# A change to a kernel

A Trainium2 kernel in raw Bass. Each change is traced through the code before it is run; then its result is given, and at the end why.

## The inputs

From the reference program:

~~~python
kernel_name = 'mk_seq_preln_d1_jaxref_r2_58f5d5'
~~~

The reference program's inputs, by name, type and shape:

~~~text
L0_attn_hidden_states: float32 [4, 1024, 1024]
L0_attn_Wq: float32 [1024, 1024]
L0_attn_bq: float32 [1024]
L0_attn_Wk: float32 [1024, 1024]
L0_attn_bk: float32 [1024]
L0_attn_Wv: float32 [1024, 1024]
L0_attn_bv: float32 [1024]
L0_ffn_weight: float32 [1024, 1024]
L0_ffn_scale_weight: float32 [1024]
L0_ffn_bias: float32 [1024]
~~~

## The kernel

This version passes the check below. Parts that the changes do not touch are left out, as marked.

~~~python
from contextlib import ExitStack
import concourse.bass as bass
from concourse import mybir
F32 = mybir.dt.float32
F32R = mybir.dt.float32r
U32 = mybir.dt.uint32
ALU = mybir.AluOpType
ACT = mybir.ActivationFunctionType
AX = mybir.AxisListType
P = 128
BATCH, SEQ, HID, HEADS = 4, 1024, 1024, 16
HD = HID // HEADS
PAIRS = HEADS // 2
KC = HID // P
TILES = SEQ // P
HALF = 512
BLK = 128
STEPS = SEQ // (2 * BLK)
TOPK = 64
EPS = 1e-5
SLICES = 3 * PAIRS
BUFS = SLICES // 2
EVENTS = STEPS + 1
MISC = 4
ROUNDS = BATCH + 1
NEWTON = 3
ROOT_GUESS = 0x5F3759DF
GUESS_LINKS = 5
LN_LINKS = GUESS_LINKS + 3 * NEWTON
SKIP = float(1 << 20)
# ... lines 31 to 36 stand in the diff
HALF_PAIRS = PAIRS // 2
def build(nc, rows_in, cols_in, wstream, bq, bk, bv, scale_ffn, bias_ffn, out):
    q_rows = nc.dram_tensor("q_rows", (SEQ * HEADS, HD), F32, kind="Internal").ap()
    ctx_rows = nc.dram_tensor("ctx_rows", (ROWS, HD), F32, kind="Internal").ap()
    stat_rows = nc.dram_tensor("stat_rows", (BATCH, 2, SEQ), F32, kind="Internal").ap()
    idx_dram = nc.dram_tensor("idx_dram", (BATCH, 2 * HEADS * TOPK), U32, kind="Internal").ap()
    q_tiles = q_rows.rearrange("(t p h) d -> p t (h d)", p=P, h=HEADS)
    ctx_tiles = ctx_rows.rearrange("(t p h) d -> p t (h d)", p=P, h=HEADS)
    out_tiles = out.rearrange("n (t p) c -> (n t) p c", p=P)
    with ExitStack() as ctx:
# ... lines 47 to 49 left out
        def sem(name):
            return ctx.enter_context(nc.semaphore(name))
        xT_hi, xT_lo = sb("xT_hi", [P, KC, SEQ], F32R), sb("xT_lo", [P, KC, SEQ], F32R)
        q_store = sb("q_store", [P, PAIRS, SEQ])
        w_raw = [sb(f"w_raw{b}", [P, KC * P]) for b in range(2)]
        w_hi = [sb(f"w_hi{b}", [P, KC * P], F32R) for b in range(2)]
        w_lo = [sb(f"w_lo{b}", [P, KC * P], F32R) for b in range(2)]
        qT_cur = sb("qT_cur", [P, SEQ])
        q_nat = sb("q_nat", [P, TILES, P])
# ... lines 59 to 65 left out
        x_buf, x_norm = sb("x_buf", [P, 2, HID]), sb("x_norm", [P, 2, HID])
        ident = sb("ident", [P, P])
        bq_c, bk_c, bv_c = sb("bq_c", [P, PAIRS]), sb("bk_c", [P, PAIRS]), sb("bv_c", [P, PAIRS])
        bias_b = sb("bias_b", [P, HID])
# ... lines 70 to 89 left out
        neg_max = sb("neg_max", [P, 4 * EVENTS])
        row_sum, row_inv = sb("row_sum", [P, 4 * EVENTS]), sb("row_inv", [P, 4 * EVENTS])
# ... lines 92 to 94 left out
        g_sum = sb("g_sum", [P, HD])
        g_ctx = sb("g_ctx", [P, PAIRS, HD])
# ... lines 97 to 102 stand in the diff
        pv = ctx.enter_context(nc.psum_tensor("pv", [P, 512], F32))
        misc = ctx.enter_context(nc.psum_tensor("misc", [P, 512], F32))
        score4 = score[:, :].rearrange("p (g k) -> p g k", g=4)
        const_in = sem("const_in"); bias_in = sem("bias_in"); ident_zero = sem("ident_zero"); ident_set = sem("ident_set")
# ... lines 107 to 109 left out
        w_split = [sem(f"w_split{b}") for b in range(2)]
# ... lines 111 to 116 left out
        xT_hi_set = sem("xT_hi_set"); xT_set = sem("xT_set")
        lin_in = [sem(f"lin_in{b}") for b in range(2)]
        ln_set = sem("ln_set"); lin_turned = sem("lin_turned"); lin_hi_set = sem("lin_hi_set"); lin_set = sem("lin_set")
        proj_done = [sem(f"proj_done{h}") for h in range(2)]
        proj_free = [sem(f"proj_free{h}") for h in range(2)]
# ... lines 122 to 125 left out
        q_stored = [sem(f"q_stored{h}") for h in range(2)]
# ... lines 127 to 132 left out
        p_turned = sem("p_turned"); pT_hi_set = sem("pT_hi_set"); pT_set = sem("pT_set")
# ... lines 134 to 138 left out
        ctx_set = sem("ctx_set")
        ctx_stored = [sem(f"ctx_stored{b}") for b in range(2)]
# ... lines 141 to 146 stand in the diff
            return lo, hi, lo - (i * BLK - BLK // 2)
        def groups(s):
# ... lines 149 to 152 left out
            return [(None, 0, 256)]
        def tile_tokens(j):
# ... lines 155 to 160 stand in the diff
        HI_AT = {(6, 4): (0, 1, 2, 3), (6, 5): (4, 5, 6, 7), (7, 0): (0, 1, 2, 3), (7, 1): (4, 5, 6, 7)}
        def column(k):
            return x_buf[:, 1, :] if k == KC - 1 else q_store[:, k, :]
        X_COUNT = 2 * TILES
        score_banks = [score[:, h * 512:h * 512 + 512] for h in range(2)]
        proj_banks, turn_banks = [proj[:, h, :] for h in range(2)], [turn[:, h * 512:h * 512 + 512] for h in range(2)]
# ... lines 167 to 171 left out
        def _(sp):
            for b in range(2):
                sp.sem_inc(q_stored[b], 16)
                sp.sem_inc(o_stored[b], 16)
# ... lines 176 to 204 left out
            def load_last_column(n, following):
                if following:
                    sp.wait_ge(rows_seen, n * TILES + TILES)
                    apart(sp)
                sp.dma_start(x_buf[:, 1, :], cols_in[n * KC + 2 * KC - 1]).then_inc(last_col_in, 16)
# ... lines 210 to 215 left out
            def spread_stats(n):
# ... lines 217 to 220 left out
                for i, dst in enumerate((mean_b, rstd_b)):
                    sp.dma_start(dst, stat_rows[n, i].partition_broadcast(P)).then_inc(stat_in, 16)
# ... lines 223 to 228 stand in the diff
                    sp.dma_start(w_raw[0][:, :], next_slices[0]).then_inc(raw_in[0], 16)
                if hp == HALF_PAIRS:
                    if following:
# ... lines 232 to 238 stand in the diff
                    sp.dma_start(w_raw[1][:, :], next_slices[1]).then_inc(raw_in[1], 16)
                store_ctx(n, hp, 2)
                if hp == HALF_PAIRS - 1 and following:
                    save_stats(n)
                store_ctx(n, hp, 3)
            def batch(n, following):
                sp.wait_ge(xT_set, n * X_COUNT + X_COUNT)
# ... lines 246 to 248 left out
                for i in range(PAIRS):
                    for h in range(2):
# ... lines 251 to 253 left out
                        sp.dma_start(q_tiles[:, 4 * h:4 * h + 4, i * P:i * P + P],
                                     q_nat[:, 4 * h:4 * h + 4, :]).then_inc(q_stored[h], 16)
# ... lines 256 to 258 left out
                for hp in range(PAIRS):
# ... lines 260 to 268 left out
                    if hp == 2:
                        load_last_column(n, following)
            for i in range(2):
                load_slice(0, i)
            sp.dma_start(bias_b[:, :], bias_ffn.partition_broadcast(P)).then_inc(bias_in, 16)
            for i in range(2, 4):
                load_slice(0, i)
# ... lines 276 to 301 stand in the diff
                pool.sem_inc(w_split[b], 1)
                pool.sem_inc(ctx_stored[b], 16)
            pool.sem_inc(ctx_set, STEPS)
            pool.memset(ident[:, :], 0.0).then_inc(ident_zero, 1)
            pool.wait_ge(ident_zero, 1)
            pool.affine_select(out=ident[:, :], in_=ident[:, :], compare_op=ALU.not_equal, fill=1.0, base=0,
# ... lines 308 to 311 left out
            def split(n, i, b, count, bank=None, done=None):
                pool.wait_ge(raw_in[b], 16 * count + 16)
                if bank is not None:
                    pool.wait_ge(proj_done[bank], done)
                apart(pool)
                pool.tensor_copy(w_hi[b][:, :], w_raw[b][:, :]).then_inc(w_hi_set, 1)
# ... lines 318 to 330 left out
            def normalise(n, hp, s):
                u = n * PAIRS + hp
                pool.wait_ge(inv_set, u * EVENTS + s + 1)
                pool.wait_ge(pv_free, u * EVENTS + s + 2)
                pool.wait_ge(ctx_stored[s % 2], u * (16 * STEPS // 2) + 16 * (s // 2) + 16)
                pool.tensor_tensor(ctx_out[:, s % 2].rearrange("p b h d -> p h b d"),
                                   pv_sum[:, s % 2].rearrange("p (h b) d -> p h b d", h=2),
                                   row_inv[:, 4 * s:4 * s + 4].rearrange("p (h b) -> p h b", h=2).unsqueeze(3)
                                   .broadcast_to([P, 2, 2, HD]),
                                   ALU.mult).then_inc(ctx_set, 1)
# ... lines 341 to 354 left out
            def gather(n, half):
                pool.wait_ge(idx_cols_in, n * 128 + 64 * half + 64)
                if half == 0:
                    for h in range(2):
                        pool.wait_ge(q_stored[h], n * (16 * PAIRS) + 16 * PAIRS + 16)
# ... lines 360 to 364 left out
            def unit(n, hp, key=True, value=True, second_half=False):
# ... lines 366 to 372 left out
                for s in range(STEPS - 1):
                    normalise(n, hp, s)
# ... lines 375 to 380 stand in the diff
                store_rows(n, 0)
                split_even(n, PAIRS + 2)
# ... lines 383 to 385 left out
                with pool.Fori(0, HALF_PAIRS) as hp:
                    unit(n, hp)
# ... lines 388 to 393 stand in the diff
                for b in range(2):
                    pool.wait_ge(ctx_stored[b], (n + 1) * (16 * PAIRS * STEPS // 2) + 16)
                pool.wait_ge(g_set, n * PAIRS + PAIRS)
                apart(pool)
                for hp in range(PAIRS):
                    pool.indirect_dma_start(ctx_rows, bass.IndirectOffsetOnAxis(ap=idx_cols[:, 1, hp:hp + 1], axis=0),
                                            g_ctx[:, hp, :], None, bounds_check=ROWS - 1, oob_is_err=False
                                            ).then_inc(scattered, 16)
                pool.wait_ge(scattered, (n + 1) * (16 * PAIRS))
            for b in range(2):
                split(0, b, b, 0)
            split_even(0, 2)
            split_by_half(0, 3)
# ... lines 407 to 419 stand in the diff
        @block.tensor
        def _(pe):
            pe.wait_ge(ident_set, 1)
            pe.wait_ge(edge_zero, 1)
            def project(b, half, bank, part):
                terms = [(w, x, k) for w, x in ((w_hi, xT_hi), (w_lo, xT_hi), (w_hi, xT_lo)) for k in range(KC)]
                for m in range(12 * part, 12 * part + 12):
                    w, x, k = terms[m]
                    mm = pe.matmul(proj[:, bank, :], w[b][:, k * P:k * P + P], x[:, k, half * HALF:half * HALF + HALF],
                                   start=(m == 0), stop=(m == 23), skip_group_check=True)
                return mm
            def project_half(n, i, half, parts=(0, 1)):
                b = i % 2
                for part in parts:
# ... lines 434 to 437 left out
                    mm = project(b, half, half, part)
                    if part == 1:
                        mm.then_inc(proj_done[half], 1)
            def project_pair(first, count, b, half, part):
                if part == 0:
                    if half == 0:
                        pe.wait_ge(w_split[b], count + 2)
                    pe.wait_ge(proj_free[b], first + half + 1)
                mm = project(b, half, b, part)
                if part == 1:
                    mm.then_inc(proj_done[b], 1)
            def turn_first(t):
                src, bank = q_store[:, t, :], (score_banks, turn_banks)[t % 2]
                pe.wait_ge(xn_set, t + 1)
                for h in range(2):
                    if t >= 2:
                        pe.wait_ge(xT_set, 2 * (t - 2) + h + 1)
                    for k in range(KC // 2):
                        c = h * HALF + k * P
                        mm = pe.transpose(bank[h][:, k * P:k * P + P], src[:, c:c + P], ident[:, :])
# ... lines 458 to 464 left out
            def turn_norms(n, half):
# ... lines 466 to 468 left out
                for t in range(TILES):
                    mm = pe.transpose(score[0:HALF_HEADS, t * P:t * P + P], norms[:, t, heads], ident[:, :])
# ... lines 471 to 498 left out
            def scores(u, s, first):
# ... lines 500 to 503 left out
                for qs, ks, first, stop in ((qT_hi, kT_hi, True, False), (qT_lo, kT_hi, False, False),
                                            (qT_hi, kT_lo, False, True)):
                    for b in range(2):
                        i = 2 * s + b
                        lo, hi, col = window(i)
                        for h in range(2):
                            r = slice(h * HD, h * HD + HD)
                            at = h * 512 + b * 256 + col
                            mm = pe.matmul(score[:, at:at + hi - lo], qs[r, i * BLK:i * BLK + BLK], ks[r, lo:hi],
                                           start=(first and b == 0), stop=stop, skip_group_check=True)
                mm.then_inc(scored, 1)
            def turn_p(u, s):
                for h in range(2):
# ... lines 517 to 519 left out
                    for b in range(2):
                        for c in range(2):
# ... lines 522 to 525 left out
                            mm = pe.transpose(turn[0:rows, col:col + P], probs[:, src:src + rows], ident[:, :])
                    mm.then_inc(p_turned, 1)
            def weigh(u, s):
                pe.wait_ge(pv_free, u * EVENTS + s + 1)
                for h in range(2):
                    pe.wait_ge(pT_set, 2 * (u * EVENTS + s) + h + 1)
                    for b in range(2):
                        g = h * 2 + b
                        for m, (pt, c) in enumerate(((pT_hi, 0), (pT_hi, 1), (pT_lo, 0), (pT_lo, 1))):
                            mm = pe.matmul(pv[:, g * P:g * P + P], pt[:, (g * 2 + c) * P:(g * 2 + c) * P + P],
                                           v_nat[:, 2 * s + b + c, h, :], start=(m == 0), stop=(m == 3))
                mm.then_inc(pv_done, 1)
            def turn_v(u, g, first):
# ... lines 539 to 543 left out
                for j, col in V_GROUPS[g]:
                    a, z = tile_tokens(j)
                    mm = pe.transpose(misc[0:z - a, col:col + P], vT[:, a:z], ident[:, :])
# ... lines 547 to 551 left out
            def global_scores(u):
                pe.wait_ge(m_set, u * MISC + 4)
                for qs, ks, first, stop in ((gq_hi, kT_hi, True, False), (gq_lo, kT_hi, False, False),
                                            (gq_hi, kT_lo, False, True)):
                    for h in range(2):
                        mm = pe.matmul(score[:, h * 512:h * 512 + 512], qs[:, :], ks[:, h * 512:h * 512 + 512],
                                       start=first, stop=stop, skip_group_check=True)
                mm.then_inc(scored, 1)
            def turn_gp(u):
                pe.wait_ge(exp_set, 2 * (u * EVENTS + EVENTS))
                apart(pe)
                for j in range(TILES + 1):
                    a, z = tile_tokens(j)
                    dst = turn[0:z - a, (j - 1) * P:j * P] if 0 < j else misc[0:64, 0:P]
                    mm = pe.transpose(dst, probs[:, a:z], ident[:, :])
                mm.then_inc(p_turned, 2)
            def global_weigh(u):
                pe.wait_ge(pT_set, 2 * (u * EVENTS + EVENTS))
                pe.wait_ge(pv_free, u * EVENTS + EVENTS)
                for m, pt in enumerate((pT_hi, pT_lo)):
                    for j in range(TILES + 1):
                        col = ((j - 1) % (TILES + 1)) * P
# ... lines 574 to 595 stand in the diff
                scores(u, 2, first)
                part(2)
                weigh(u, 1)
                turn_p(u, 2)
                scores(u, 3, first)
                part(3)
# ... lines 602 to 604 left out
                part(4)
                global_scores(u)
                weigh(u, 3)
# ... lines 608 to 613 stand in the diff
                if part == 0 and b == 0:
                    pe.wait_ge(xT_set, (half + 1) * (X_COUNT // 2))
                project_pair(0, 0, b, half, part)
# ... lines 617 to 647 left out
            for b in range(2):
                for part in range(2):
                    opening_q(b, 1, part)
            head(0)
            with pe.Fori(0, BATCH - 1) as n:
# ... lines 653 to 686 stand in the diff
                act.sem_inc(proj_free[h], 1)
            act.wait_ge(ident_set, 1)
            act.copy(probs[:, 0:1], ident[:, 0:1])
            turn8 = turn[:, :].rearrange("p (k t) -> p k t", k=KC)
# ... lines 691 to 696 left out
            def column_hi(n, i, half):
                k, tok = COLS[i], slice(half * HALF, half * HALF + HALF)
                act.wait_ge(col_scaled, n * KC + i + 1)
                if i == 0:
                    act.wait_ge(proj_done[1], n * SLICES + SLICES - 1 + half)
# ... lines 702 to 757 left out
            def exps(u, s):
                for h in range(2):
                    act.wait_ge(max_set, 2 * (u * EVENTS + s) + h + 1)
                    for b in range(2):
                        lo, hi, col = window(2 * s + b)
# ... lines 763 to 771 left out
            def p_hi_out(u, s):
                for h in range(2):
                    act.wait_ge(p_turned, 2 * (u * EVENTS + s) + h + 1)
                    act.copy(pT_hi[:, h * 512:h * 512 + 512], turn[:, h * 512:h * 512 + 512]).then_inc(pT_hi_set, 1)
            def gp_hi_out(u):
                act.wait_ge(p_turned, 2 * (u * EVENTS + EVENTS))
                act.copy(pT_hi[:, 0:1024], turn[:, :])
                act.copy(pT_hi[:, 1024:1152], misc[:, 0:P]).then_inc(pT_hi_set, 2)
            pv4 = pv[:, :].rearrange("p (g d) -> p g d", g=4)
            def pv_lo_out(u, s):
                act.wait_ge(pv_done, u * EVENTS + s + 1)
                act.copy(pv_lo[:, :, :], pv4[:, :, HD:P]).then_inc(pv_lo_set, 1)
            def g_lo_out(u):
# ... lines 785 to 790 stand in the diff
                    if last:
                        if following:
                            early_q_out(n + 1, b, h)
                    elif b == 0:
                        v_out(n, hp + 1, h)
                    else:
                        k_hi_out(n, hp + 1, h)
                def columns(place):
# ... lines 799 to 807 stand in the diff
                out(0, 0)
# ... lines 809 to 823 left out
                if not last:
                    act.wait_ge(scored, u * EVENTS + EVENTS)
# ... lines 826 to 829 left out
                out(0, 1)
# ... lines 831 to 836 stand in the diff
                    for h in range(2):
# ... lines 838 to 866 left out
            act.wait_ge(sums_set, TILES - FIRST)
# ... lines 868 to 877 left out
                    early_q_out(0, hp, h)
# ... lines 879 to 899 stand in the diff
            dve.sem_inc(o_set, 2)
# ... lines 901 to 906 left out
            dve.memset(v_nat[HD:P, 0:TILES + 1:TILES, :, :].bitcast(F32), 0.0).then_inc(edge_zero, 1)
# ... lines 908 to 913 left out
            turn8 = turn[:, :].rearrange("p (k t) -> p k t", k=KC)
# ... lines 915 to 922 left out
            def moments(src, i, last=True, seen=None):
                for half in range(2):
                    stats = dve.bn_stats(ln_stats[:, i, half, :], src[:, half * 512:half * 512 + 512])
                if seen is not None:
                    stats.then_inc(seen, 1)
                elif last:
                    stats.then_inc(ln_step, 1)
            def roots(steps, size=1, at=0, between=None, stages=(0, 1), given=None):
                links = [1 if 0 in stages else GUESS_LINKS]
                link = link_of(steps, links, between)
                var, minus_half, bits, rstd, sq, less = (x[:, at:at + size] for x in (ln_var, ln_minus_half, ln_bits, ln_rstd,
                                                                                      ln_sq, ln_less))
                if 0 in stages:
                    dve.wait_ge(ln_step, steps + 1)
                    apart(dve)
                    if given is not None:
                        last = given()
                    else:
                        for i in range(at, at + size):
                            last = dve.bn_aggr(ln_mv[:, i, :], ln_stats[:, i, :, :].rearrange("p a b -> p (a b)"))
                    link(last)
                    dve.tensor_scalar(minus_half, ln_mv[:, at:at + size, 1], EPS, -0.5, ALU.add, ALU.mult)
                    link(dve.tensor_scalar(var, ln_mv[:, at:at + size, 1], EPS, None, ALU.add))
                    link(dve.tensor_scalar(bits, var.bitcast(U32), 1, None, ALU.logical_shift_right))
                    link(dve.tensor_scalar(rstd.bitcast(U32), bits, -1.0, float(ROOT_GUESS), ALU.mult, ALU.add))
                    assert links[0] == GUESS_LINKS
                if 1 in stages:
                    for _ in range(NEWTON):
                        link(dve.tensor_tensor(sq, rstd, rstd, ALU.mult))
                        link(dve.tensor_tensor(less, sq, minus_half, ALU.mult))
                        link(dve.scalar_tensor_tensor(rstd, less, 1.5, rstd, ALU.add, ALU.mult))
                    assert links[0] == LN_LINKS
            def normalise(src, dst, i, done):
                dve.tensor_scalar(dst, src, ln_mv[:, i, 0:1], ln_rstd[:, i:i + 1], ALU.subtract, ALU.mult).then_inc(done, 1)
            FIRST_STEPS = 2 * LN_LINKS
            ROW_STEPS = (BATCH - 1) * LN_LINKS
# ... lines 959 to 1055 left out
            def v_lo_out(u, g):
                dve.wait_ge(m_hi_set, u * MISC + g + 1)
                for rows, j, step, count, col in V_PIECES[g]:
                    tiles = slice(j, j + step * (count - 1) + 1, step)
                    last = dve.tensor_tensor(v_nat[0:rows, tiles, :, HD:P],
# ... lines 1061 to 1082 left out
            def p_lo_out(u, s):
                for h in range(2):
                    cols = slice(h * 512, h * 512 + 512)
# ... lines 1086 to 1100 left out
            def pv_sums(u, s):
                dve.wait_ge(pv_lo_set, u * EVENTS + s + 1)
                dve.wait_ge(ctx_set, u * STEPS + s + STEPS - 1)
                dve.tensor_tensor(pv_sum[:, s % 2], pv4[:, :, 0:HD], pv_lo[:, :, :], ALU.add).then_inc(pv_free, 1)
# ... lines 1105 to 1111 left out
            def g_out(n, u, hp):
                dve.wait_ge(pv_lo_set, u * EVENTS + EVENTS)
                dve.tensor_tensor(g_sum[0:64, :], pv4[0:64, 0, 0:HD], pv_lo[0:64, 0, :], ALU.add)
                dve.tensor_tensor(g_sum[64:P, :], pv4[64:P, 1, 0:HD], pv_lo[64:P, 0, :], ALU.add).then_inc(pv_free, 1)
# ... lines 1116 to 1121 stand in the diff
                    if k < len(top):
                        top_find(n, 1, top[k])
                        if top[k] == TOP_STEPS - 1:
                            top_rows(n, 1)
                def columns(place):
                    for i in SCALE_AT.get((hp, place), ()):
# ... lines 1128 to 1137 stand in the diff
                inverses(u, 0)
                top_norms(1)
# ... lines 1140 to 1144 left out
                inverses(u, 1)
                top_norms(2)
# ... lines 1147 to 1152 stand in the diff
                top_norms(3)
# ... lines 1154 to 1167 stand in the diff
                pv_sums(u, 3)
# ... lines 1169 to 1174 stand in the diff
                if following and hp < HALF_PAIRS - 1:
                    row_moments(n, hp + 1)
# ... lines 1177 to 1182 stand in the diff
                moments(q_store[:, t, :], t, last=(t == FIRST - 1))
            def first_normalise(t):
                normalise(q_store[:, t, :], q_store[:, t, :], t, xn_set)
            def given_means():
                dve.wait_ge(neg_set, 1)
                dve.tensor_scalar(ln_mv[:, FIRST:TILES, 0], first_neg[:, :], -1.0, None, ALU.mult).then_inc(ln_step, 1)
            def given_variances():
                dve.wait_ge(squares_set, TILES - FIRST)
# ... lines 1191 to 1205 left out
            def batch(n, following):
# ... lines 1207 to 1224 left out
                attend(n, 0, 0, range(3, 9), following)
                attend(n, 1, 0, range(9, 15), following)
                attend(n, 2, 0, range(15, 21), following)
                attend(n, 3, 0, range(21, TOP_STEPS), following)
                for hp in range(HALF_PAIRS, PAIRS):
                    attend(n, hp, 1, (), following)
# ... lines 1231 to 1250 stand in the diff
                if half == 0:
# ... lines 1252 to 1272 stand in the diff
    from concourse.bass_utils import run_bass_kernel_spmd
    nc = bacc.Bacc("TRN2", target_bir_lowering=False, num_devices=1)
    def slices(w):
        return np.asarray(w).reshape(KC, P, PAIRS, P).transpose(2, 1, 0, 3).reshape(PAIRS, P, KC * P)
# ... lines 1277 to 1296 left out
~~~

## The check

Each version is built for the chip and then run in the instruction-level simulator with its race detector on. The run must end, and the outputs must be finite and agree with the reference within bounds. A version can fail by a data race, a semaphore race, a deadlock, NaN or inf, wrong values, a read of memory that it has not written, or a refusal by the build. The simulator fills memory that was never written with NaN and refuses most reads of bytes that still belong to an earlier tile.

## Change 1, to the kernel above

~~~diff
--- before.py
+++ after.py
@@ -31,6 +31,8 @@
 ROWS = BATCH * SEQ * HEADS
 TOKENS = BATCH * SEQ
 OUT_TILES = TOKENS // P
+AHEAD = 2
+REST = OUT_TILES - AHEAD
 TOP_STEPS = 3 * (TOPK // 8)
 TOP_LINKS = TOP_STEPS + 5
 HALF_HEADS = HEADS // 2
@@ -97,6 +99,9 @@
         lin_c, lin_h = q_store[:, 0:2, :], q_store[:, 2:4, :]
         lin_hb, lin_o = q_store[:, 4:6, :], q_store[:, 6:8, :]
         xlT_hi, xlT_lo = [kT_hi, qT_hi], [kT_lo, qT_lo]
+        ahead_h = [x_buf[:, 0, :], x_norm[:, 0, :]]
+        ahead_c = [q_nat[:, :, :].rearrange("p t d -> p (t d)"), qT_cur[:, :]]
+        ahead_hb = [w_raw[b][:, :] for b in range(AHEAD)]
         proj = ctx.enter_context(nc.psum_tensor("proj", [P, 2, 512], F32))
         score = ctx.enter_context(nc.psum_tensor("score", [P, 1024], F32))
         turn = ctx.enter_context(nc.psum_tensor("turn", [P, 1024], F32))
@@ -141,6 +146,12 @@
         g_set = sem("g_set"); scattered = sem("scattered")
         h_set = sem("h_set"); hb_set = sem("hb_set"); lin_done = [sem(f"lin_done{h}") for h in range(2)]
         o_set = sem("o_set")
+        ahead_in = [sem(f"ahead_in{b}") for b in range(AHEAD)]
+        ahead_h_set = sem("ahead_h_set"); ahead_hb_set = sem("ahead_hb_set"); ahead_norm_set = sem("ahead_norm_set")
+        ahead_turned = sem("ahead_turned"); ahead_hi_set = sem("ahead_hi_set"); ahead_split = sem("ahead_split")
+        ahead_done = [sem(f"ahead_done{b}") for b in range(AHEAD)]
+        ahead_out = [sem(f"ahead_out{b}") for b in range(AHEAD)]
+        ahead_stored = sem("ahead_stored")
         o_stored = [sem(f"o_stored{b}") for b in range(2)]
         def window(i):
             lo, hi = max(0, i * BLK - BLK // 2), min(SEQ, (i + 1) * BLK + BLK // 2)
@@ -155,6 +166,8 @@
             return max(0, P * j - 64), min(SEQ, P * j + 64)
         V_GROUPS = [[(0, 0), (8, 128), (1, 256), (2, 384)], [(3, 0), (4, 128), (5, 256), (6, 384)], [(7, 0)]]
         V_PIECES = [[(64, 0, TILES, 2, 0), (P, 1, 1, 2, 256)], [(P, 3, 1, 4, 0)], [(P, 7, 1, 1, 0)]]
+        AHEAD_AT = {(5, 0): ("add", 0), (5, 1): ("add", 1), (5, 2): ("moments", 0), (5, 3): ("moments", 1), (5, 4): ("roots", 0),
+                    (6, 0): ("roots", 1), (6, 2): ("normalise", 0), (6, 3): ("normalise", 1)}
         COLS = list(range(KC - 3)) + [KC - 1, KC - 3, KC - 2]
         SCALE_AT = {(4, 1): (0,), (4, 2): (1,), (4, 3): (2,), (4, 6): (3,), (5, 1): (4,), (5, 2): (5,), (5, 3): (6,), (6, 1): (7,)}
         LO_AT = {(6, 4): (0, 1, 2), (6, 5): (3, 4), (6, 6): (5, 6, 7), (7, 1): (0, 1, 2, 3), (7, 2): (4, 5, 6, 7)}
@@ -223,6 +236,23 @@
             def spread_scale(n):
                 sp.wait_ge(top_step, (n + 1) * (2 * TOP_LINKS))
                 sp.dma_start(rstd_b, scale_ffn.partition_broadcast(P)).then_inc(stat_in, 16)
+            def load_ahead(n):
+                sp.wait_ge(scattered, 16 * PAIRS)
+                for h in range(2):
+                    sp.wait_ge(q_stored[h], (n + 1) * (16 * PAIRS) + 16)
+                for b in range(AHEAD):
+                    sp.dma_start(ahead_h[b], rows_in[b]).then_inc(ahead_in[b], 16)
+                    sp.dma_start(ahead_c[b], ctx_tiles[:, b, :]).then_inc(ahead_in[b], 16)
+            def load_x(t, b):
+                sp.dma_start(x_buf[:, b, :], rows_in[t + AHEAD]).then_inc(lin_in[b], 16)
+                sp.dma_start(lin_c[:, b, :], ctx_tiles[:, t + AHEAD, :]).then_inc(lin_in[b], 16)
+            def load_first():
+                sp.wait_ge(scattered, 16 * (BATCH - 1) * PAIRS)
+                sp.wait_ge(xT_set, ROUNDS * X_COUNT)
+                sp.wait_ge(ahead_norm_set, 1)
+                sp.wait_ge(ahead_hb_set, 1)
+                load_x(0, 0)
+                load_x(1, 1)
             def stores(n, hp, next_slices, following):
                 if next_slices:
                     sp.wait_ge(w_split[0], n * BUFS + PAIRS // 2 + 3 + hp)
@@ -232,7 +262,10 @@
                         spread_stats(n)
                     else:
                         spread_scale(n)
+                        load_ahead(n)
                 store_ctx(n, hp, 0)
+                if hp == PAIRS - 1 and not following:
+                    load_first()
                 store_ctx(n, hp, 1)
                 if next_slices:
                     sp.wait_ge(w_split[1], n * BUFS + PAIRS // 2 + 3 + hp)
@@ -276,26 +309,23 @@
             with sp.Fori(0, BATCH - 1) as n:
                 batch(n, True)
             batch(BATCH - 1, False)
-            def load_x(t, b):
-                sp.dma_start(x_buf[:, b, :], rows_in[t]).then_inc(lin_in[b], 16)
-                sp.dma_start(lin_c[:, b, :], ctx_tiles[:, t, :]).then_inc(lin_in[b], 16)
             def load_pair(j):
                 for b in range(2):
                     sp.wait_ge(h_set, 2 * j + b + 1)
                     apart(sp)
                     load_x(2 * j + 2 + b, b)
-            EARLY = (BATCH - 1) * TILES
-            sp.wait_ge(scattered, 16 * (BATCH - 1) * PAIRS)
-            sp.wait_ge(xT_set, ROUNDS * X_COUNT)
-            load_x(0, 0)
-            load_x(1, 1)
+            EARLY = (BATCH - 1) * TILES - AHEAD
+            for b in range(AHEAD):
+                sp.wait_ge(ahead_out[b], 2)
+                sp.dma_start(out_tiles[b], ahead_c[b]).then_inc(ahead_stored, 16)
             with sp.Fori(0, EARLY // 2 - 1) as j:
                 load_pair(j)
             sp.wait_ge(scattered, 16 * BATCH * PAIRS)
-            with sp.Fori(EARLY // 2 - 1, OUT_TILES // 2 - 1) as j:
+            with sp.Fori(EARLY // 2 - 1, REST // 2 - 1) as j:
                 load_pair(j)
             for b in range(2):
-                sp.wait_ge(o_stored[b], 16 + 16 * OUT_TILES // 2)
+                sp.wait_ge(o_stored[b], 16 + 16 * REST // 2)
+            sp.wait_ge(ahead_stored, 16 * AHEAD)
         @block.gpsimd
         def _(pool):
             for b in range(2):
@@ -375,6 +405,10 @@
                 if value:
                     split_value(n, hp)
                 normalise(n, hp, STEPS - 1)
+            def add_bias_ahead(n, b):
+                pool.wait_ge(ahead_h_set, b + 1)
+                pool.wait_ge(w_split[b], (n + 1) * BUFS + 1)
+                pool.tensor_tensor(ahead_hb[b], ahead_h[b], bias_b[:, :], ALU.add).then_inc(ahead_hb_set, 1)
             def batch(n, following):
                 for i in range(4, PAIRS + 2):
                     split_by_half(n, i)
@@ -388,6 +422,10 @@
                 unit(n, HALF_PAIRS, second_half=True)
                 unit(n, PAIRS - 3)
                 unit(n, PAIRS - 2, value=following)
+                if not following:
+                    pool.wait_ge(bias_in, 16)
+                    for b in range(AHEAD):
+                        add_bias_ahead(n, b)
                 unit(n, PAIRS - 1, key=following, value=following)
                 if following:
                     split_by_half(n, SLICES + 3)
@@ -407,13 +445,12 @@
             with pool.Fori(0, BATCH - 1) as n:
                 batch(n, True)
             batch(BATCH - 1, False)
-            pool.wait_ge(bias_in, 16)
             def add_bias(t, b):
                 pool.wait_ge(h_set, t + 1)
                 pool.tensor_tensor(lin_hb[:, b, :], lin_h[:, b, :], bias_b[:, :], ALU.add).then_inc(hb_set, 1)
             add_bias(0, 0)
             add_bias(1, 1)
-            with pool.Fori(1, OUT_TILES // 2) as j:
+            with pool.Fori(1, REST // 2) as j:
                 for b in range(2):
                     pool.wait_ge(o_set, 4 * j + 2 * b)
                     add_bias(2 * j + b, b)
@@ -574,22 +611,69 @@
                         mm = pe.matmul(pv[:, 0:256], pt[:, col:col + P], v_nat[:, j, :, :].rearrange("p h d -> p (h d)"),
                                        start=(m == 0 and j == 0), stop=(m == 1 and j == TILES))
                 mm.then_inc(pv_done, 1)
+            def turn_lin(t, b):
+                pe.wait_ge(ln_set, t + 1)
+                if not (isinstance(t, int) and t == 0):
+                    pe.wait_ge(lin_set, t)
+                for k in range(KC):
+                    mm = pe.transpose(turn[:, k * P:k * P + P], x_norm[:, b, k * P:k * P + P], ident[:, :])
+                mm.then_inc(lin_turned, 1)
+            def linear(t, b, half):
+                if half == 0:
+                    pe.wait_ge(lin_set, t + 1)
+                pe.wait_ge(o_set, 2 * t + half + 1)
+                if isinstance(t, int) and t == 0:
+                    pe.wait_ge(ahead_out[half], 2)
+                terms = [(x, w, k) for x, w in ((xlT_hi, xT_hi), (xlT_lo, xT_hi), (xlT_hi, xT_lo)) for k in range(KC)]
+                for m, (x, w, k) in enumerate(terms):
+                    mm = pe.matmul(proj[:, half, :], x[b][:, k * P:k * P + P], w[:, k, half * 512:half * 512 + 512],
+                                   start=(m == 0), stop=(m == 23), skip_group_check=True)
+                mm.then_inc(lin_done[half], 1)
+            def turn_ahead(b):
+                pe.wait_ge(ahead_norm_set, b + 1)
+                if b == 0:
+                    pe.wait_ge(pT_set, 2 * ((BATCH * PAIRS - 1) * EVENTS))
+                else:
+                    pe.wait_ge(ahead_split, b)
+                for k in range(KC):
+                    mm = pe.transpose(turn[:, k * P:k * P + P], ahead_c[b][:, k * P:k * P + P], ident[:, :])
+                mm.then_inc(ahead_turned, 1)
+            def linear_ahead(b, half, part):
+                if part == 0:
+                    if half == 0:
+                        pe.wait_ge(ahead_split, b + 1)
+                        pe.wait_ge(proj_free[b], BATCH * SLICES + 1)
+                    else:
+                        pe.wait_ge(ahead_out[b], half)
+                mm = project(b, half, b, part)
+                if part == 1:
+                    mm.then_inc(ahead_done[b], 1)
             def attend(n, hp, following=True, last=False):
                 u = n * PAIRS + hp
                 first = n * SLICES + PAIRS + 2 * hp
+                ahead = last and not following
                 def part(k):
-                    if not following:
-                        return
                     if last and k % 4 == 0:
                         pe.wait_ge(xT_set, (n + 1) * X_COUNT + (k // 4 + 1) * (X_COUNT // 2))
-                    project_pair(first + 2, n * BUFS + PAIRS // 2 + 1 + hp, (k // 2) % 2, k // 4, k % 2)
+                    if ahead:
+                        linear_ahead((k // 2) % 2, k // 4, k % 2)
+                    else:
+                        project_pair(first + 2, n * BUFS + PAIRS // 2 + 1 + hp, (k // 2) % 2, k // 4, k % 2)
+                if ahead:
+                    turn_ahead(0)
                 scores(u, 0, first)
                 turn_v(u, 0, first)
                 part(0)
+                if ahead:
+                    turn_ahead(1)
                 turn_v(u, 1, first)
+                if ahead:
+                    part(1)
+                    pe.wait_ge(ahead_split, AHEAD)
                 turn_p(u, 0)
                 scores(u, 1, first)
-                part(1)
+                if not ahead:
+                    part(1)
                 turn_v(u, 2, first)
                 weigh(u, 0)
                 turn_p(u, 1)
@@ -608,6 +692,9 @@
                 part(5)
                 turn_gp(u)
                 part(6)
+                if ahead:
+                    pe.wait_ge(pT_set, 2 * (u * EVENTS + EVENTS))
+                    turn_lin(0, 0)
                 part(7)
                 global_weigh(u)
             def opening_q(b, half, part):
@@ -653,34 +740,20 @@
                 rest(n, True)
                 head(n + 1)
             rest(BATCH - 1, False)
-            def turn_lin(t, b):
-                pe.wait_ge(ln_set, t + 1)
-                if not (isinstance(t, int) and t == 0):
-                    pe.wait_ge(lin_set, t)
-                for k in range(KC):
-                    mm = pe.transpose(turn[:, k * P:k * P + P], x_norm[:, b, k * P:k * P + P], ident[:, :])
-                mm.then_inc(lin_turned, 1)
-            def linear(t, b, half):
-                if half == 0:
-                    pe.wait_ge(lin_set, t + 1)
-                pe.wait_ge(o_set, 2 * t + half + 1)
-                terms = [(x, w, k) for x, w in ((xlT_hi, xT_hi), (xlT_lo, xT_hi), (xlT_hi, xT_lo)) for k in range(KC)]
-                for m, (x, w, k) in enumerate(terms):
-                    mm = pe.matmul(proj[:, half, :], x[b][:, k * P:k * P + P], w[:, k, half * 512:half * 512 + 512],
-                                   start=(m == 0), stop=(m == 23), skip_group_check=True)
-                mm.then_inc(lin_done[half], 1)
-            turn_lin(0, 0)
-            pe.wait_ge(xT_set, ROUNDS * X_COUNT)
-            with pe.Fori(0, OUT_TILES // 2 - 1) as j:
+            for b in range(2):
+                linear(b, b, 0)
+                turn_lin(b + 1, 1 - b)
+                linear(b, b, 1)
+            with pe.Fori(1, REST // 2 - 1) as j:
                 for b in range(2):
                     linear(2 * j + b, b, 0)
                     turn_lin(2 * j + b + 1, 1 - b)
                     linear(2 * j + b, b, 1)
-            linear(OUT_TILES - 2, 0, 0)
-            turn_lin(OUT_TILES - 1, 1)
-            linear(OUT_TILES - 2, 0, 1)
-            linear(OUT_TILES - 1, 1, 0)
-            linear(OUT_TILES - 1, 1, 1)
+            linear(REST - 2, 0, 0)
+            turn_lin(REST - 1, 1)
+            linear(REST - 2, 0, 1)
+            linear(REST - 1, 1, 0)
+            linear(REST - 1, 1, 1)
         @block.scalar
         def _(act):
             for h in range(2):
@@ -785,6 +858,13 @@
                 act.wait_ge(pv_done, u * EVENTS + EVENTS)
                 act.copy(pv_lo[0:64, 0, :], pv4[0:64, 0, HD:P])
                 act.copy(pv_lo[64:P, 0, :], pv4[64:P, 1, HD:P]).then_inc(pv_lo_set, 1)
+            def lin_hi(t, b):
+                act.wait_ge(lin_turned, t + 1)
+                act.copy(xlT_hi[b][:, :].rearrange("p (k t) -> p k t", k=KC), turn8).then_inc(lin_hi_set, 1)
+            def ahead_hi(b):
+                act.wait_ge(ahead_turned, b + 1)
+                act.wait_ge(proj_done[b], BATCH * SLICES)
+                act.copy(w_hi[b][:, :].rearrange("p (k t) -> p k t", k=KC), turn8).then_inc(ahead_hi_set, 1)
             def attend(n, hp, following=True, early=False, last=False):
                 u = n * PAIRS + hp
                 def out(b, h):
@@ -799,9 +879,13 @@
                     if early or last:
                         for i in HI_AT.get((hp, place), ()):
                             column_hi(n, i, int(last))
+                if last and not following:
+                    ahead_hi(0)
                 v_hi_out(u, 0)
                 exps(u, 0)
                 columns(0)
+                if last and not following:
+                    ahead_hi(1)
                 v_hi_out(u, 1)
                 p_hi_out(u, 0)
                 exps(u, 1)
@@ -831,6 +915,8 @@
                 gp_hi_out(u)
                 columns(6)
                 out(1, 1)
+                if last and not following:
+                    lin_hi(0, 0)
                 g_lo_out(u)
             def batch(n, following):
                 for hp in range(2):
@@ -879,21 +965,17 @@
             with act.Fori(0, BATCH - 1) as n:
                 batch(n, True)
             batch(BATCH - 1, False)
-            def lin_hi(t, b):
-                act.wait_ge(lin_turned, t + 1)
-                act.copy(xlT_hi[b][:, :].rearrange("p (k t) -> p k t", k=KC), turn8).then_inc(lin_hi_set, 1)
             def store_out(t, b):
                 act.wait_ge(o_set, 2 * t + 4)
                 apart(act)
-                act.dma_start(out_tiles[t], lin_o[:, b, :]).then_inc(o_stored[b], 16)
-            lin_hi(0, 0)
+                act.dma_start(out_tiles[t + AHEAD], lin_o[:, b, :]).then_inc(o_stored[b], 16)
             lin_hi(1, 1)
-            with act.Fori(0, OUT_TILES // 2 - 1) as j:
+            with act.Fori(0, REST // 2 - 1) as j:
                 for b in range(2):
                     store_out(2 * j + b, b)
                     lin_hi(2 * j + b + 2, b)
             for b in range(2):
-                store_out(OUT_TILES - 2 + b, b)
+                store_out(REST - 2 + b, b)
         @block.vector
         def _(dve):
             dve.sem_inc(pv_free, 1)
@@ -1116,6 +1198,50 @@
                 dve.wait_ge(pv_free, u * EVENTS + EVENTS + 1)
                 dve.tensor_scalar(g_ctx[:, bass.ds(hp, 1), :].rearrange("p a d -> p (a d)"), g_sum[:, :],
                                   row_inv[:, 4 * STEPS:4 * STEPS + 1], None, ALU.mult).then_inc(g_set, 1)
+            def ahead_norm(what, k):
+                steps = FIRST_STEPS + ROW_STEPS
+                if what == "add":
+                    dve.wait_ge(ahead_in[k], 32)
+                    dve.tensor_tensor(ahead_h[k], ahead_h[k], ahead_c[k], ALU.add).then_inc(ahead_h_set, 1)
+                elif what == "moments":
+                    dve.wait_ge(ahead_h_set, k + 1)
+                    moments(ahead_h[k], k, last=(k == AHEAD - 1))
+                elif what == "roots":
+                    roots(steps, AHEAD, stages=(k,))
+                else:
+                    normalise(ahead_h[k], ahead_c[k], k, ahead_norm_set)
+            def ahead_lo(b):
+                dve.wait_ge(ahead_hi_set, b + 1)
+                lo, hi = (x[b][:, :].rearrange("p (k t) -> p k t", k=KC) for x in (w_lo, w_hi))
+                dve.tensor_tensor(lo, turn8, hi.bitcast(F32), ALU.subtract).then_inc(ahead_split, 1)
+            def out_ahead(b, half):
+                cols = slice(half * HALF, half * HALF + HALF)
+                dve.wait_ge(ahead_done[b], half + 1)
+                dve.wait_ge(ahead_turned, b + 1)
+                dve.wait_ge(ahead_hb_set, b + 1)
+                dve.tensor_tensor(ahead_c[b][:, cols], proj[:, b, :], ahead_hb[b][:, cols], ALU.add).then_inc(ahead_out[b], 1)
+            def lin_moments(t, b, turn2):
+                dve.wait_ge(lin_in[b], 32 * turn2 + 32)
+                if not (isinstance(t, int) and t < 2):
+                    dve.wait_ge(hb_set, t - 1)
+                    dve.wait_ge(lin_turned, t - 1)
+                dve.tensor_tensor(lin_h[:, b, :], x_buf[:, b, :], lin_c[:, b, :], ALU.add).then_inc(h_set, 1)
+                dve.wait_ge(h_set, t + 1)
+                moments(lin_h[:, b, :], 0)
+            def lin_roots(t):
+                roots(FIRST_STEPS + ROW_STEPS + LN_LINKS + t * LN_LINKS)
+            def lin_normalise(t, b):
+                if isinstance(t, int) and t == 0:
+                    dve.wait_ge(ahead_hb_set, AHEAD)
+                normalise(lin_h[:, b, :], x_norm[:, b, :], 0, ln_set)
+            def lin_norm(t, b, turn2):
+                lin_moments(t, b, turn2)
+                lin_roots(t)
+                lin_normalise(t, b)
+            def lin_lo(t, b):
+                dve.wait_ge(lin_hi_set, t + 1)
+                lo, hi = (x[b][:, :].rearrange("p (k t) -> p k t", k=KC) for x in (xlT_lo, xlT_hi))
+                dve.tensor_tensor(lo, turn8, hi.bitcast(F32), ALU.subtract).then_inc(lin_set, 1)
             def attend(n, hp, half, top=(), following=True):
                 u, last = n * PAIRS + hp, hp == PAIRS - 1
                 def top_norms(k):
@@ -1128,10 +1254,17 @@
                         column_scale(n, i, following)
                     for i in LO_AT.get((hp, place), ()):
                         column_lo(n, i, int(last))
+                    if not following and (hp, place) in AHEAD_AT:
+                        ahead_norm(*AHEAD_AT[hp, place])
+                ahead = last and not following
+                if ahead:
+                    ahead_lo(0)
                 maxima(u, 0)
                 v_lo_out(u, 0)
                 top_norms(0)
                 columns(0)
+                if ahead:
+                    ahead_lo(1)
                 v_lo_out(u, 1)
                 p_lo_out(u, 0)
                 maxima(u, 1)
@@ -1147,6 +1280,8 @@
                 columns(2)
                 pv_sums(u, 1)
                 p_lo_out(u, 2)
+                if ahead:
+                    out_ahead(0, 0)
                 maxima(u, 3)
                 inverses(u, 2)
                 pad_q(n, u, hp, half)
@@ -1154,14 +1289,20 @@
                 if following and hp == HALF_PAIRS - 1:
                     row_roots(n, 0)
                 columns(3)
+                if ahead:
+                    lin_moments(0, 0, 0)
                 pv_sums(u, 2)
                 gq_lo_out(u)
                 p_lo_out(u, 3)
+                if ahead:
+                    out_ahead(1, 0)
                 inverses(u, 3)
                 top_norms(4)
                 if following and hp == HALF_PAIRS - 1:
                     row_roots(n, 1)
                 columns(4)
+                if ahead:
+                    lin_roots(0)
                 global_maxima(u)
                 if not last:
                     k_lo_out(n, hp + 1, 0)
@@ -1169,6 +1310,9 @@
                 if not last:
                     split_q(u + 1, hp + 1)
                 columns(5)
+                if ahead:
+                    lin_normalise(0, 0)
+                    out_ahead(0, 1)
                 gp_lo_out(u)
                 inverses(u, STEPS)
                 top_norms(5)
@@ -1177,6 +1321,9 @@
                 columns(6)
                 if not last:
                     k_lo_out(n, hp + 1, 1)
+                if ahead:
+                    lin_lo(0, 0)
+                    out_ahead(1, 1)
                 g_out(n, u, hp)
             def first_moments(t):
                 dve.wait_ge(first_in[t % 4], 16 * (t // 4) + 16)
@@ -1231,20 +1378,6 @@
             with dve.Fori(0, BATCH - 1) as n:
                 batch(n, True)
             batch(BATCH - 1, False)
-            def lin_norm(t, b, turn2):
-                dve.wait_ge(lin_in[b], 32 * turn2 + 32)
-                if not (isinstance(t, int) and t < 2):
-                    dve.wait_ge(hb_set, t - 1)
-                    dve.wait_ge(lin_turned, t - 1)
-                dve.tensor_tensor(lin_h[:, b, :], x_buf[:, b, :], lin_c[:, b, :], ALU.add).then_inc(h_set, 1)
-                dve.wait_ge(h_set, t + 1)
-                moments(lin_h[:, b, :], 0)
-                roots(FIRST_STEPS + ROW_STEPS + t * LN_LINKS)
-                normalise(lin_h[:, b, :], x_norm[:, b, :], 0, ln_set)
-            def lin_lo(t, b):
-                dve.wait_ge(lin_hi_set, t + 1)
-                lo, hi = (x[b][:, :].rearrange("p (k t) -> p k t", k=KC) for x in (xlT_lo, xlT_hi))
-                dve.tensor_tensor(lo, turn8, hi.bitcast(F32), ALU.subtract).then_inc(lin_set, 1)
             def lin_out(t, b, half, turn2):
                 cols = slice(half * 512, half * 512 + 512)
                 dve.wait_ge(lin_done[half], t + 1)
@@ -1252,21 +1385,19 @@
                     dve.wait_ge(hb_set, t + 1)
                     dve.wait_ge(o_stored[b], 16 * turn2 + 16)
                 dve.tensor_tensor(lin_o[:, b, cols], proj[:, half, :], lin_hb[:, b, cols], ALU.add).then_inc(o_set, 1)
-            lin_norm(0, 0, 0)
-            lin_lo(0, 0)
             lin_norm(1, 1, 0)
-            with dve.Fori(0, OUT_TILES // 2 - 1) as j:
+            with dve.Fori(0, REST // 2 - 1) as j:
                 for b in range(2):
                     lin_out(2 * j + b, b, 0, j)
                     lin_lo(2 * j + b + 1, 1 - b)
                     lin_norm(2 * j + b + 2, b, j + 1)
                     lin_out(2 * j + b, b, 1, j)
-            last = OUT_TILES // 2 - 1
-            lin_out(OUT_TILES - 2, 0, 0, last)
-            lin_lo(OUT_TILES - 1, 1)
-            lin_out(OUT_TILES - 2, 0, 1, last)
-            lin_out(OUT_TILES - 1, 1, 0, last)
-            lin_out(OUT_TILES - 1, 1, 1, last)
+            last = REST // 2 - 1
+            lin_out(REST - 2, 0, 0, last)
+            lin_lo(REST - 1, 1)
+            lin_out(REST - 2, 0, 1, last)
+            lin_out(REST - 1, 1, 0, last)
+            lin_out(REST - 1, 1, 1, last)
 def kernel(**inputs):
     import numpy as np
     import concourse.bacc as bacc
~~~

### Trace

1. The diff by hunk, without judgement.
 - Constants: AHEAD=2, REST=30.
 - Aliases: `ahead_h` is x_buf[:,0] and x_norm[:,0]; `ahead_c` is q_nat and qT_cur; `ahead_hb` is w_raw[0..1].
 - Thirteen new semaphores, and the AHEAD_AT table.
 - SP: `load_ahead` (pair 4, last batch), `load_first` (pair 7), tile offset by 2, stores of tiles 0 and 1.
 - Pool: `add_bias_ahead` before unit 7; loop to REST//2.
 - PE: linear helpers moved up; `turn_ahead`, `linear_ahead`, `turn_lin(0, 0)` inside pair 7.
 - ACT: `ahead_hi` into w_hi, `lin_hi(0, 0)` moved into pair 7.
 - DVE: ahead norm at pairs 5 and 6; `ahead_lo`, `out_ahead` and the split-up lin_norm in pair 7.

2. Are the aliases free when `load_ahead` writes them? It waits `q_stored[h]` at 4*128+16 = 528. That is the initial 16 plus four batches of eight stores, so every q_nat store has landed, and with it the transposes that filled q_nat. Before it, `spread_scale` waits `top_step` at (n+1)*2*TOP_LINKS, so the norms and selection of batch 3 are over. x_buf[:,0] and x_norm[:,0] carry row data only while `following`; SP passed batch 3's opening `xT_set` wait first. The declarations of mean_b and rstd_b are left out. `scattered` at 128 means batch 0 is complete, and tiles 0 and 1 belong to batch 0. Each `ahead_in[b]` is met only at its full 32, as the Trainium skill requires of DMA semaphores.

3. Does w_raw get overwritten too early? Pool waits `w_split[b]` at 4*12+1 = 49. The initial increment plus 48 slices per buffer gives 49, and PE's last projection wait, 36+4+1+6+2, is also 49. So the last split of each buffer is finished. Unit 6 still has `key=True` and only later units drop it, so 49 is reached before Pool's own wait must pass. It closes.

4. Norm counters: `moments` increments ln_step once, at k=1; stage 0 then makes 4 links and stage 1 makes 9, for 14 = LN_LINKS. `lin_roots(0)` starts at FIRST+ROW+LN_LINKS, one full set later. The ahead roots end at (6,0) and the normalises at (6,2) and (6,3) read ln_mv[:,0:2] before `lin_roots` at pair 7 rewrites it. Counts agree.

5. Pair 7, first part. `turn_ahead(0)` waits pT_set 2*31*9 = 558, when unit 30's last reader of `turn` has finished. ACT copies w_hi[0] after `proj_done[0]` 96 = 4*24, hence after all reads of that weight; DVE writes w_lo[0] after `ahead_hi_set`. `linear_ahead(0,0,0)` waits ahead_split 1 and proj_free 97 (initial 1 plus 96). `turn_ahead(1)` waits ahead_split 1, so `turn` has been read by ACT and DVE. PE then waits ahead_split 2 before `turn_p(u, 0)`. No bank of `turn` is shared at once.

6. Can ACT's `ahead_hi(1)` jam against scores? ACT order is v_hi_out 0, exps 0, columns 0, then ahead_hi(1), which needs PE past part(0). part(0) needs ahead_split 1, from ACT's first item and DVE's first item. DVE takes maxima, v_lo_out 0, then ahead_lo(1). None of these needs `turn_v(u, 1)` or `turn_p`. No cycle.

7. Operands: w_hi[b] is arranged (k t), so `project(b, half, b, part)` takes lhsT [feature, token] and rhs xT[:,k,half], giving token rows by output columns, as `linear` does. k=0..7 of `part` gives (b,half,part) = (0,0,0),(0,0,1),(1,0,0),(1,0,1),(0,1,0)... xT_set waits are 72 and 80; half 0 is finished in pair 6, half 1 at (7,2).

8. PSUM banks: half 1 of tile b waits `ahead_out[b]` 1, so DVE has drained proj bank b. `linear(0,0,half)` waits ahead_out[half] 2, and half equals bank. `linear(1,1,·)` waits o_set 3 and 4, above the initial 2. The Trainium skill says a write by TensorE and a read by VectorE in one bank and quadrant collide; these waits separate them.

9. Pair 7, SP against DVE. SP stores step 0, then `load_first` waits xT_set 80 before stores 1 to 3. Does the 80 need store 1? DVE reaches columns(2) after pv_sums 0 and before pv_sums 1; of Pool's normalise calls only the one at s=3 needs this unit's store 1. DVE's `pv_sums(u,3)` needs ctx_set u*4+6, which is normalise s=1. So SP is released. `lin_moments` then waits lin_in[0] 32 after columns(3), later than columns(2). x_buf[:,0] is reloaded after ahead_norm_set 1 and ahead_hb_set 1, both readers of it.

10. Late pair 7. part(4) needs out_ahead(0,0), after p_lo_out 2, already fed by turn_p 2. part(6) needs out_ahead(1,0), after p_lo_out 3; turn_p 3's exact line is left out, but it belongs before global work. DVE's out_ahead(0,1) needs part(5), before turn_gp is consumed by gp_lo_out. PE then waits pT_set for gp_lo_out and issues turn_lin(0,0), with ln_set 1 set earlier. out_ahead(1,1) needs part(7), which follows turn_lin and waits on nothing later. ACT's lin_hi precedes g_lo_out, and global_weigh does not wait on it. No cycle.

11. lin_hi(0,0) overwrites kT_hi. Its last reader is `global_scores`; lin_turned comes from a later PE instruction, and the Trainium skill states that matmuls complete in program order. kT_lo follows through lin_hi_set. x_norm[:,0] is overwritten by `lin_normalise(0, 0)` after ahead_hb_set 2, Pool's read of ahead_h[1].

12. Tail: load_pair reaches t=29, tile 31. EARLY=22, so the first loop ends at t=21, tile 23, inside batches 0 to 2. Pool at j=1 waits o_set 4 = 2+2. PE peels tiles 0 and 1, then j=1..13, then 28 and 29. ACT starts at lin_hi(1,1). o_stored ends at 16+240 per buffer, ahead_stored at 32. Removed waits on xT_set and bias_in are met earlier on the same queues.

13. ahead_c[b] is written by out_ahead only after ahead_turned b+1, and SP stores it after ahead_out 2; nothing writes it later.

14. No fault was found. The riskiest access is w_hi[b] reused for the transposed tile; it is closed by `act.wait_ge(proj_done[b], BATCH * SLICES)`. The residue lies in left-out readers of qT_cur and x_norm. The forecast is that the version passes.

Verdict before the run: it passes the check (chance of passing: 80 in 100).

### Result

The version passed the check.

## Why change 1 passed

A near version deadlocked:

~~~text
DeadlockException: Deadlock detected!
simulate(): machine quiescent with 20 timeline(s) still parked — deadlock:
  Core 0: PL waits for DVE, DVE waits for SP, SP waits for PL.
  The program has branches, so an instruction said to be still to come may never run.
  Core 0: PL is stuck at I-1756 (EventSemaphore, just before kernel.py:363): pv_free (Sem179) is 158 and must be >= 159. DVE I-9444 (TensorTensor, kernel.py:1183) would add 
~~~

From that version to this one:

~~~diff
--- before.py
+++ after.py
@@ -244,4 +244,14 @@
                     sp.dma_start(ahead_h[b], rows_in[b]).then_inc(ahead_in[b], 16)
                     sp.dma_start(ahead_c[b], ctx_tiles[:, b, :]).then_inc(ahead_in[b], 16)
+            def load_x(t, b):
+                sp.dma_start(x_buf[:, b, :], rows_in[t + AHEAD]).then_inc(lin_in[b], 16)
+                sp.dma_start(lin_c[:, b, :], ctx_tiles[:, t + AHEAD, :]).then_inc(lin_in[b], 16)
+            def load_first():
+                sp.wait_ge(scattered, 16 * (BATCH - 1) * PAIRS)
+                sp.wait_ge(xT_set, ROUNDS * X_COUNT)
+                sp.wait_ge(ahead_norm_set, 1)
+                sp.wait_ge(ahead_hb_set, 1)
+                load_x(0, 0)
+                load_x(1, 1)
             def stores(n, hp, next_slices, following):
                 if next_slices:
@@ -255,4 +265,6 @@
                         load_ahead(n)
                 store_ctx(n, hp, 0)
+                if hp == PAIRS - 1 and not following:
+                    load_first()
                 store_ctx(n, hp, 1)
                 if next_slices:
@@ -298,7 +310,4 @@
                 batch(n, True)
             batch(BATCH - 1, False)
-            def load_x(t, b):
-                sp.dma_start(x_buf[:, b, :], rows_in[t + AHEAD]).then_inc(lin_in[b], 16)
-                sp.dma_start(lin_c[:, b, :], ctx_tiles[:, t + AHEAD, :]).then_inc(lin_in[b], 16)
             def load_pair(j):
                 for b in range(2):
@@ -307,10 +316,4 @@
                     load_x(2 * j + 2 + b, b)
             EARLY = (BATCH - 1) * TILES - AHEAD
-            sp.wait_ge(scattered, 16 * (BATCH - 1) * PAIRS)
-            sp.wait_ge(xT_set, ROUNDS * X_COUNT)
-            sp.wait_ge(ahead_norm_set, 1)
-            sp.wait_ge(ahead_hb_set, 1)
-            load_x(0, 0)
-            load_x(1, 1)
             for b in range(AHEAD):
                 sp.wait_ge(ahead_out[b], 2)
~~~

The weakest place is SP's queue in pair 7 of the last batch. DVE's `lin_moments(0, 0, 0)` waits for `lin_in[0]`, and `pv_sums(u, 2)` stands behind it.

In the near version `load_x(0, 0)` came after `batch(BATCH - 1, False)`, so after every context store. With STEPS = 4, EVENTS = 5 and u = 31, `normalise` waits for `pv_free` u * EVENTS + s + 2 = 157 + s. The message's 159 is therefore s = 2, and 158 means that `pv_sums` 0 and 1 are done. Pool waits for `pv_sums(u, 2)`, likely I-9444. DVE waits for SP's load. SP likely stands at `store_ctx(n, hp, 2)`, which needs Pool's `normalise` 2. That is the printed ring.

The passing version calls `load_first()` between `store_ctx(n, hp, 0)` and `store_ctx(n, hp, 1)`. Its `xT_set` wait of 80 is met by DVE's `columns(2)`, before `lin_moments`. Pool's `normalise` 2 needs store 0, already issued; of the `normalise` calls only 3 needs store 1. So the load never waits for something behind DVE's own wait.

The deciding rule comes from the code and the message: each queue waits in its written order, so a load that a consumer needs must not stand behind work that this consumer releases only after its own wait for that load.

The trace in hindsight. Step 9 decided it: it placed `load_first` after store 0, found `xT_set` 80 reached at `columns(2)`, and found that of the `normalise` calls only 3 needs store 1.

Step 5 is false: "pT_set 2*31*9 = 558". EVENTS is STEPS + 1 = 5, so the wait is 2*31*5 = 310; the conclusion about `turn` stands.

Step 14 named the reuse of `w_hi[b]` as riskiest, while the near run shows that SP's load order broke. Step 10 guessed the place of `turn_p` 3, whose line is left out; step 14 left readers of `qT_cur` and `x_norm` open. The pass settles these for the simulator. A chip run: not run.

To carry over. When the consumer of a tail load is drawn forward into a loop's last iteration, follow the consumer's wait back through the loading queue and check that no earlier wait there needs work that the consumer issues after its own wait.
